# A change to a kernel

A Trainium2 kernel in raw Bass. Each change is traced through the code before it is run; then its result is given, and at the end why.

## The inputs

From the reference program:

~~~python
kernel_name = 'mk_vit_tower_postln_d1_tok_img768_r4_9e1d5a'
~~~

The reference program's inputs, by name, type and shape:

~~~text
x: float32 [16, 3, 64, 64]
L0_tok_W0: float32 [64, 48]
L0_tok_b0: float32 [64]
L0_tok_W1: float32 [64, 192]
L0_tok_b1: float32 [64]
L0_tok_W2: float32 [64, 768]
L0_tok_b2: float32 [64]
L0_tok_Wf: float32 [192, 192]
L0_tok_bf: float32 [192]
L0_tok_idx0: int32 [4096]
L0_tok_idx1: int32 [1024]
L0_tok_idx2: int32 [256]
L0_attn_Wq: float32 [192, 192]
L0_attn_Wk: float32 [192, 192]
L0_attn_Wv: float32 [192, 192]
L0_attn_Wo: float32 [192, 192]
L0_attn_Wg: float32 [192, 192]
L0_attn_lr_weight: float32 [12, 1, 192]
L0_attn_lr_bias: float32 [12, 1]
L0_attn_learnable_token_idx: float32 [16]
L0_attn_norm_weight: float32 [12, 16]
L0_attn_norm_bias: float32 [12, 16]
L0_attn_post_norm_weight: float32 [192]
L0_attn_post_norm_bias: float32 [192]
L0_attn_W1: float32 [12, 16, 64]
L0_attn_b1: float32 [12, 1, 64]
L0_attn_W2: float32 [12, 64, 16]
L0_attn_b2: float32 [12, 1, 16]
L0_ffn_w1: float32 [192, 96]
L0_ffn_b1: float32 [96]
L0_ffn_w2: float32 [96, 8]
L0_ffn_b2: float32 [8]
L0_ffn_down_w: float32 [8, 192, 256]
L0_ffn_down_b: float32 [8, 256]
L0_ffn_up_w: float32 [8, 256, 192]
L0_ffn_gamma: float32 [192]
L0_ffn_beta: float32 [192]
~~~

## The kernel

This version passes the check below. Parts that the changes do not touch are left out, as marked.

~~~python
import numpy as np
import concourse.bass as bass
from concourse import mybir
from contextlib import ExitStack
F32 = mybir.dt.float32
U32 = mybir.dt.uint32
ALU = mybir.AluOpType
ACT = mybir.ActivationFunctionType
AX = mybir.AxisListType.X
P = 128
B, T, W = 16, 256, 192
NH, D, F = 12, 16, 64
MB = 16
NS = T // MB
BH = P // MB
NU = NS * B // BH
WB = W - P
GP, CH, EMB = 16, 3, 64
SIDES = (64, 32, 16)
DIN = tuple(CH * (64 // s) ** 2 for s in SIDES)
# ... lines 21 to 23 left out
BANK = 512
NBANK = 8
EPS_INNER, EPS_LN, EPS_GATE = 1e-6, 1e-5, 1e-8
GELU_C, GELU_A, GELU_D = 0.79788456, 0.044715, 0.1070322243
def bcast(ap, axis, n):
    ap = ap.unsqueeze(axis)
    shape = list(ap.shape)
    shape[axis] = n
    return ap.broadcast_to(shape)
def rsqrt_steps(tag):
    return [f"{tag}eps", f"{tag}half", f"{tag}seed"] + [f"{tag}newton{k}" for k in range(9)]
def rsqrt(nc, step, own, y, a, x, var, eps, tag):
    V = nc.vector
# ... lines 37 to 60 left out
def tokenizer(nc, A, hT, LR, ident):
# ... lines 62 to 75 left out
    with ExitStack() as ctx:
        sb = lambda name, shape, dt=F32: ctx.enter_context(nc.sbuf_tensor(name, shape, dt))
        sem = lambda name: ctx.enter_context(nc.semaphore(name))
# ... lines 79 to 83 left out
        G2 = sb("G2", [T2, GP * B * DIN[2]])
# ... lines 85 to 87 left out
        X2T = sb("X2T", [K2, GP // 2, B * T2])
# ... lines 89 to 103 left out
        HA = sb("HA", [P, 2, BANK])
        HB = sb("HB", [WB + 1, 2, BANK])
        LE = sb("LE", [NH, NCOL])
        bank = [ctx.enter_context(nc.psum_tensor(f"tok_bank{i}", [P, BANK], F32)) for i in range(NBANK)]
        idx_loaded, weights_loaded = sem("tok_idx_loaded"), sem("tok_weights_loaded")
        gathered = [sem(f"gathered{i}") for i in range(3)]
        filled, act_emptied, dve_emptied = sem("tok_filled"), sem("tok_act_emptied"), sem("tok_dve_emptied")
        padded, levels_done, ones_set = sem("tok_padded"), sem("tok_levels_done"), sem("tok_ones_set")
        h_stored, lr_steps = [sem("h_stored0"), sem("h_stored1")], sem("lr_steps")
        emptied = {"act": act_emptied, "dve": dve_emptied}
        NLOAD = 16
        with nc.Block() as block:
            @block.sync
            def _(sp):
# ... lines 118 to 130 left out
                for dst, src in loads:
                    sp.dma_start(dst, src).then_inc(weights_loaded, 16)
                for i in range(NS // 2):
                    sp.wait_ge(act_emptied, emptied_by[J_H + 3 * i])
                    sp.dma_start(hT[4 * i:4 * i + 4, 0:P, :].rearrange("u f k -> f u k"),
                                 HA[:, i % 2, :].rearrange("p (u k) -> p u k", u=4)).then_inc(h_stored[i % 2], 16)
# ... lines 137 to 147 stand in the diff
                nc.gpsimd.memset(HB[WB:WB + 1, :, :], 1.0).then_inc(ones_set, 1)
                pool.wait_ge(idx_loaded, 48)
                for g in range(GP):
                    n1, n2 = B * DIN[1], B * DIN[2]
                    nc.gpsimd.indirect_dma_start(
                        G1[:, g * n1:(g + 1) * n1], None, A["x1"],
                        bass.IndirectOffsetOnAxis(idx1[:, g:g + 1], 0)).then_inc(gathered[1], 16)
                    nc.gpsimd.indirect_dma_start(
                        G2[:, g * n2:(g + 1) * n2], None, A["x2"],
                        bass.IndirectOffsetOnAxis(idx2[:, g:g + 1], 0)).then_inc(gathered[2], 16)
                for j in range(2 * GP):
                    n0 = B * DIN[0]
                    nc.gpsimd.indirect_dma_start(
                        G0[:, j * n0:(j + 1) * n0], None, A["x0"],
                        bass.IndirectOffsetOnAxis(idx0[:, j:j + 1], 0)).then_inc(gathered[0], 16)
# ... lines 163 to 258 left out
            def _(dve):
# ... lines 260 to 275 left out
                nc.vector.tensor_tensor(D1[EMB:P], Y1[EMB:P, :, 1:T1 + 2], Y1[EMB:P, :, 0:T1 + 1],
                                        ALU.subtract).then_inc(padded, 1)
                nc.vector.tensor_tensor(D2[:], Y2[:, :, 1:T2 + 2], Y2[:, :, 0:T2 + 1], ALU.subtract).then_inc(padded, 1)
                dve.wait_ge(padded, 6)
                for Y, Df, rows, t, out in ((Y1, D1, slice(EMB, P), T1, YA), (Y2, D2, slice(0, EMB), T2, YB)):
                    R = T // t
                    o = out[rows, :].rearrange("p (b k r) -> p b k r", b=B, r=R)
                    for r in range(R):
                        w = (r + 0.5) / R - 0.5
                        first = 0 if w < 0 else 1
# ... lines 286 to 289 left out
                for i in range(NS // 2):
                    k = J_H + 3 * i + 1
                    if i >= 2:
                        dve.wait_ge(h_stored[i % 2], 32 * (i // 2))
                    dve.wait_ge(filled, k + 1)
                    nc.vector.tensor_copy(HB[0:WB, i % 2, :], bank[k % NBANK][0:WB, :]).then_inc(dve_emptied, 1)
                dve.wait_ge(filled, J_LR + 1)
                nc.vector.tensor_scalar(LR[:], bank[J_LR % NBANK][:, 0:NU * NH], float(D), float(D),
                                        ALU.mult, ALU.add).then_inc(lr_steps, 1)
# ... lines 299 to 307 stand in the diff
PADDED = SLOTS + [None] * (-NJ % 4)
# ... lines 309 to 321 stand in the diff
        return ACT_STEPS.index(job) + 1
    return DVE_STEPS.index(DVE_OF.get(job, job)) + 1
def scan(nc, A, hT, attn, q_dram, LR, ident):
    with ExitStack() as ctx:
        sb = lambda name, shape: ctx.enter_context(nc.sbuf_tensor(name, shape, F32))
        two = lambda name, shape: [sb(f"{name}_{i}", shape) for i in range(2)]
        sem = lambda name: ctx.enter_context(nc.semaphore(name))
        HD, HF, HP = NH * D, NH * F, NH * P
        block_mask = sb("block_mask", [P, P])
# ... lines 331 to 333 left out
        half_last = sb("half_last", [P, 2])
        recip = sb("recip", [P, MB])
        lnw, lnb, lnw2 = sb("lnw", [P, HD]), sb("lnb", [P, HD]), sb("lnw2", [P, HD])
        WqkvA, WqkvB = sb("WqkvA", [P, 3 * W]), sb("WqkvB", [WB, 3 * W])
        w2_small = sb("w2_small", [P, NH // 2, D])
        W1s = two("W1s", [P, HF])
        b1s = two("b1s", [P, HF])
        W2s = two("W2s", [P, HP // 2])
        W2T = two("W2T", [P, HF])
        b2s = two("b2s", [P, HD])
        hA, hB = two("hA", [P, P]), two("hB", [WB, P])
        QKV = sb("QKV", [P, 3 * W])
        K_bd, Q_bd = two("K_bd", [P, HP]), sb("Q_bd", [P, HP])
        KT, QT = sb("KT", [P, HP]), two("QT", [P, HP])
        M1T, M2T = two("M1T", [P, HP]), sb("M2T", [P, HP])
        target, tt = two("target", [P, HD]), sb("tt", [P, HD])
# ... lines 350 to 358 stand in the diff
        G1 = sb("G1v", [P, HF])
        out = two("scan_out", [P, HD])
        bank = [ctx.enter_context(nc.psum_tensor(f"scan_bank{i}", [P, BANK], F32)) for i in range(NBANK)]
        consts_loaded, consts_made, state_made = sem("consts_loaded"), sem("consts_made"), sem("state_made")
# ... lines 363 to 369 stand in the diff
            def __init__(self, i, c):
                self.i, self.c = i, c
                self.n, self.u, self.p = c % 2, (c - 1) % 2, c % 2
            def at(self, each, k, back=0):
                const = each * (self.c - back) + k
                return const if isinstance(self.i, int) else self.i * (2 * each) + const
        def bank_of(s, job):
            return bank[(s.c * NP + SLOT_OF[job]) % NBANK]
        def act_at(s, name, back=0):
            return s.at(per["act"], ACT_STEPS.index(name) + 1, back)
        def dve_at(s, name, back=0):
            return s.at(per["dve"], DVE_STEPS.index(name) + 1, back)
        def pool_at(s, name, back=0):
            return s.at(per["pool"], POOL_STEPS.index(name) + 1, back)
        def pe_at(s, job, back=0):
            return s.at(NJ, SLOTS.index(job) + 1, back)
        def steps(eng, first, body, last, sign_off=None):
            first(Step(0, 0))
            with eng.Fori(0, NU // 2) as i:
                body(Step(i, 1))
                body(Step(i, 2))
            last(Step(0, NU + 1))
        head = lambda ap, h, n: ap[:, h * n:(h + 1) * n]
        SPLIT = [(0, 2, 4, 6), (1, 3, 5, 7), (8, 10), (9, 11)]
        PLACE = {h: n for n, h in enumerate(h for hs in SPLIT for h in hs)}
        rows_of = lambda h: slice(F * (h % 2), F * (h % 2) + F)
        heads4 = lambda ap: ap.rearrange("p (h n) -> p h n", n=P)
        def split_view(ap, k):
            part = ap[:, 0:8 * P] if k < 2 else ap[:, 8 * P:]
            return part.rearrange("p (h two n) -> p two h n", two=2, n=P)[:, k % 2]
        def split_bank(pb, k):
            return pb[:, 0:len(SPLIT[k]) * P].rearrange("p (h n) -> p h n", n=P)
        def split_mask(m, k):
            return bcast(m[:, :], 1, len(SPLIT[k]))
        with nc.Block() as block:
            @block.sync
            def _(sp):
# ... lines 407 to 418 left out
                assert len(loads) == 14 + 2 * BH
                for dst, src in loads:
                    sp.dma_start(dst, src).then_inc(consts_loaded, 16)
# ... lines 422 to 451 stand in the diff
                def free(s, job):
                    step, slot = PREV[SLOT_OF[job]]
                    prev = PADDED[slot]
                    r = READER[prev]
# ... lines 456 to 467 stand in the diff
                        q = nc.tensor.transpose(head(pb, m, P), head(src, h, P), ident[:])
                    q.then_inc(pe_filled, 1)
                def kq(s):
                    pe.wait_ge(pool_done, pool_at(s, "k_bd"))
                    for k in range(3):
                        transposes(s, "kqT", k, K_bd[s.n], range(4 * k, 4 * k + 4))
                    pe.wait_ge(pool_done, pool_at(s, "q_bd"))
                    for k in range(3):
                        transposes(s, "kqT", 3 + k, Q_bd, range(4 * k, 4 * k + 4))
                def w2T(s):
                    transposes(s, "w2T", 0, W2s[s.p], range(4))
                    transposes(s, "w2T", 1, W2s[s.p], range(4, 6))
                def m1(s):
                    pe.wait_ge(act_done, act_at(s, "kqT5"))
                    for k in range(3):
                        pb = free(s, f"m1{k}")
                        for m in range(4):
# ... lines 485 to 490 stand in the diff
                        for m, h in enumerate(hs):
                            q = product(head(pb, m, F), h)
                        q.then_inc(pe_filled, 1)
                def xbT(s):
                    pe.wait_ge(act_done, act_at(s, "gelu_b", 1))
                    transposes(s, "xbT", 0, X2b, range(4))
                    transposes(s, "xbT", 1, X2b, range(4, 6))
                def split_jobs(s, job, product):
                    for k in range(4):
                        pb = free(s, f"{job}{k}")
                        for m, h in enumerate(SPLIT[k]):
                            q = product(head(pb, m, P), h)
                        q.then_inc(pe_filled, 1)
# ... lines 504 to 510 stand in the diff
                        nc.tensor.matmul(o, head(XbT[rows_of(h)], h // 2, P), head(W2s[s.p][rows_of(h)], h // 2, P),
                                         start=True, stop=False)
                        return nc.tensor.matmul(o, head(M2T, PLACE[h], P), head(G2bd[s.p], h, P), start=False, stop=True)
                    split_jobs(s, "z2b", product)
                def w2(s):
                    for k, qs in enumerate((range(4), range(4, 6))):
# ... lines 517 to 523 left out
                            q = nc.tensor.matmul(pb[:, 2 * P:2 * P + HD], neg_last[:], G2[s.p][:], start=True, stop=True)
                        q.then_inc(pe_filled, 1)
                def skip(s, a, b=None):
# ... lines 527 to 562 stand in the diff
                        return nc.tensor.matmul(o, head(M1T[s.u], h, P), head(G1, h, F), start=False, stop=True)
                    by64(s, "z1b", product)
                    by64(s, "w1", lambda o, h: nc.tensor.matmul(o, head(K_bd[s.u], h, P), head(G1, h, F), start=True, stop=True))
                    for k, c in enumerate((slice(0, BANK), slice(BANK, HF))):
                        pb = free(s, f"b1{k}")
# ... lines 568 to 581 stand in the diff
                def skip(s, a, b=None):
                    act.wait_ge(act_done, s.at(per["act"], ACT_STEPS.index(a)))
                    act.sem_inc(act_done, (ACT_STEPS.index(b) if b else len(ACT_STEPS)) - ACT_STEPS.index(a))
                def evac(s, job, dst, width=BANK, **kw):
# ... lines 586 to 594 stand in the diff
                    for k in range(3):
                        evac(s, f"kqT{k}", KT[:, k * BANK:(k + 1) * BANK])
                    for k in range(3):
                        evac(s, f"kqT{3 + k}", QT[s.n][:, k * BANK:(k + 1) * BANK])
# ... lines 599 to 651 stand in the diff
                    dve.wait_ge(dve_done, s.at(per["dve"], DVE_STEPS.index(a)))
                    dve.sem_inc(dve_done, (DVE_STEPS.index(b) if b else len(DVE_STEPS)) - DVE_STEPS.index(a))
                def own(s, name):
                    dve.wait_ge(dve_done, dve_at(s, name))
                def step(ins):
                    ins.then_inc(dve_done, 1)
                V = nc.vector
                by_head = lambda ap: ap.rearrange("p (h d) -> p h d", h=NH)
                stat = lambda k: bcast(st[:, k, :], 2, D)
                def halves(s, job, emit):
# ... lines 662 to 669 stand in the diff
                                                    split_bank(bank_of(s, f"attn{k}"), k), 1.0,
                                                    split_mask(neg_tril, k), ALU.add, ALU.mult))
                def diagonal(s, job, fold, dst, b2):
                    for k in range(4):
                        dve.wait_ge(pe_filled, pe_at(s, f"{job}{k}"))
                        step(V.tensor_tensor(split_view(Zm[:], k), split_bank(bank_of(s, f"{job}{k}"), k),
                                             split_mask(block_mask, k), ALU.mult))
                    own(s, f"{job}3")
# ... lines 678 to 712 stand in the diff
                    own(s, "mean")
                    step(V.scalar_tensor_tensor(by_head(zc[:]), stat(0), -1.0 / D, by_head(z[:]), ALU.mult, ALU.add))
                    own(s, "center")
# ... lines 716 to 725 left out
                    dve.wait_ge(pool_done, pool_at(s, "t2", 1))
# ... lines 727 to 730 left out
                    own(s, "gx_xh")
                    step(V.tensor_reduce(st[:, 4, :], by_head(zs[:]), AX, ALU.add))
# ... lines 733 to 765 stand in the diff
                    ins.then_inc(consts_made, 1)
                    made[0] += 1
# ... lines 768 to 776 left out
                V.tensor_scalar(neg_last[:], block_mask[:], half_last[:, 1:2], None, ALU.mult).then_inc(state_made, 1)
                for k in range(2):
# ... lines 779 to 785 stand in the diff
GU = 4
NG = NU // GU
GPE = ["gate0", "gate1", "oT0", "oT1", "h0", "h1", "hT0", "hT1"]
# ... lines 789 to 802 left out
class Group:
    def __init__(self, i, c):
        self.i, self.c = i, c
    def at(self, names, name, back=0):
        each = len(names)
        return self.i * (2 * each) + each * (self.c + 1 - back) + names.index(name) + 1
    def row(self, n, first=0):
# ... lines 810 to 814 left out
def layer_norm(nc, step, own, src, dst, stats, mv, rs, eps, tag):
    V = nc.vector
# ... lines 817 to 819 left out
    mean2, diff, m2, var = (mv[:, k, :] for k in range(4))
# ... lines 821 to 834 left out
def attention_out(nc, A, hT, attn, q_dram, h2_dram, H2TA, H2TB, ident):
    with ExitStack() as ctx:
        sb = lambda name, shape: ctx.enter_context(nc.sbuf_tensor(name, shape, F32))
        two = lambda name, shape: [sb(f"{name}_{i}", shape) for i in range(2)]
        sem = lambda name: ctx.enter_context(nc.semaphore(name))
# ... lines 840 to 842 left out
        lnw, lnb = sb("lnw3", [P, W]), sb("lnb3", [P, W])
        O, Qr, hA, hB = two("O", [P, GU, W]), two("Qr", [P, GU, W]), two("ghA", [P, GU, P]), two("ghB", [WB, GU, P])
        sq, ist = sb("sq3", [P, GU, W]), sb("ist", [P, 5, GU * NH])
# ... lines 846 to 849 left out
        bank = [ctx.enter_context(nc.psum_tensor(f"out_bank{i}", [P, BANK], F32)) for i in range(NBANK)]
# ... lines 851 to 853 left out
        pe_filled, act_done, dve_done = sem("o_pe_filled"), sem("o_act_done"), sem("o_dve_done")
        bank_of = {name: bank[k] for k, name in enumerate(GPE)}
# ... lines 856 to 869 left out
                def body(s):
                    store(s)
                    sp.wait_ge(pe_filled, s.at(GPE, "h1"))
                    load(s, 2)
# ... lines 874 to 933 left out
                def body(s):
                    def evac(name, dst, src, func=ACT.Copy):
                        act.wait_ge(pe_filled, s.at(GPE, name))
                        nc.scalar.activation(dst, src, func).then_inc(act_done, 1)
                    act.wait_ge(dve_done, s.at(GDVE, "gated", 1))
                    for k in range(2):
                        evac(f"gate{k}", gate[:, 2 * k:2 * k + 2, :], unit_pair(bank_of[f"gate{k}"]), ACT.Gelu_apprx_tanh)
                    evac("oT0", oTA[:], bank_of["oT0"][:, :])
                    evac("oT1", oTB[:], bank_of["oT1"][0:WB, :])
                    evac("hT0", H2TA[:, s.row(P)], bank_of["hT0"][:, :])
                    evac("hT1", H2TB[0:WB, s.row(P)], bank_of["hT1"][0:WB, :])
# ... lines 945 to 987 left out
def experts(nc, A, out_dram, h2_dram, H2TA, H2TB):
    with ExitStack() as ctx:
        sb = lambda name, shape: ctx.enter_context(nc.sbuf_tensor(name, shape, F32))
        two = lambda name, shape: [sb(f"{name}_{i}", shape) for i in range(2)]
        sem = lambda name: ctx.enter_context(nc.semaphore(name))
# ... lines 993 to 1005 left out
        bank = [ctx.enter_context(nc.psum_tensor(f"moe_bank{i}", [P, BANK], F32)) for i in range(NBANK)]
        router_loaded, weights_loaded, ones_set = sem("router_loaded"), sem("moe_weights_loaded"), sem("moe_ones_set")
        in_loaded = [sem("h2_loaded0"), sem("h2_loaded1")]
        out_stored = [sem("y_stored0"), sem("y_stored1")]
        r_filled, r_act, r_dve = sem("router_filled"), sem("router_act"), sem("router_dve")
        pe_filled, act_done, dve_done = sem("m_pe_filled"), sem("m_act_done"), sem("m_dve_done")
        z_bank = lambda c: bank[c % 4]
        y_bank = lambda e, k: bank[4 + 2 * (e % 2) + k]
        with nc.Block() as block:
# ... lines 1015 to 1103 left out
            def _(act):
# ... lines 1105 to 1110 left out
                def body(s):
                    for c in range(EC):
                        act.wait_ge(pe_filled, s.at(MPE, f"z{c}"))
                        prev = c // 2 - 2
                        act.wait_ge(pe_filled, s.at(MPE, f"y{prev}_1") if prev >= 0 else s.at(MPE, f"y{prev + E}_1", 1))
                        nc.scalar.activation(Z[:, c % 4, :], z_bank(c)[:, :], ACT.Gelu).then_inc(act_done, 1)
                groups(act, body)
            @block.vector
            def _(dve):
# ... lines 1120 to 1151 left out
                dve.sem_inc(dve_done, len(MDVE))
                def body(s):
                    step = lambda ins: ins.then_inc(dve_done, 1)
                    own = lambda name: dve.wait_ge(dve_done, s.at(MDVE, name))
                    a, h = acc[s.c], h2[s.c]
                    dve.wait_ge(in_loaded[s.c], s.i * 16 + 16)
                    dve.wait_ge(out_stored[s.c], s.i * 16 + 16)
                    for e in range(E):
                        for j in range(GU):
                            if j % 2 == 0:
                                dve.wait_ge(pe_filled, s.at(MPE, f"y{e}_{j // 2}"))
# ... lines 1163 to 1174 left out
                    step(V.tensor_tensor(a[:], a[:], h[:], ALU.add))
                    own("residual")
                    layer_norm(nc, step, own, one, one, stats, mv, rs, EPS_LN, "f_")
# ... lines 1178 to 1186 stand in the diff
        with nc.sbuf_tensor("LR", [P, NU * NH], F32) as LR:
            tokenizer(nc, A, hT, LR, ident)
            scan(nc, A, hT, attn, q_dram, LR, ident)
# ... lines 1190 to 1236 left out
~~~

## The check

Each version is built for the chip and then run in the instruction-level simulator with its race detector on. The run must end, and the outputs must be finite and agree with the reference within bounds. A version can fail by a data race, a semaphore race, a deadlock, NaN or inf, wrong values, a read of memory that it has not written, or a refusal by the build. The simulator fills memory that was never written with NaN and refuses most reads of bytes that still belong to an earlier tile. The race detector takes semaphore waits and drains, with what follows from them, as order. Queue order serves between TensorE's matmuls and transposes, except in the row-tile case below; on another engine it does not order a compute instruction's write after an earlier compute instruction's read, whatever the distance. It also counts as data races, when nothing orders them, two engines on one PSUM bank and 32-partition quadrant, reads included; two matmuls from different row tiles of one tiling mode into one bank and quadrant; and two Pool instructions in which different Q7 cores both read or both write the same 16 partitions, the cores being counted from each operand's start partition. A wait on an engine's compute instruction covers its earlier compute instructions. Most reads of SBUF or PSUM bytes last written under another tensor's name are refused, padding included.

## Change 1, to the kernel above

~~~diff
--- before.py
+++ after.py
@@ -137,11 +137,11 @@
                     sp.wait_ge(dve_emptied, emptied_by[J_H + 3 * i + 1])
                     sp.dma_start(hT[4 * i:4 * i + 4, P:W, :].rearrange("u f k -> f u k"),
                                  HB[0:WB, i % 2, :].rearrange("p (u k) -> p u k", u=4)).then_inc(h_stored[i % 2], 16)
-                for u in range(2):
-                    sp.dma_start(hT[NU + u, 0:P, :], HA[:, 1, u * P:(u + 1) * P]).then_inc(h_stored[u], 16)
-                    sp.dma_start(hT[NU + u, P:W, :], HB[0:WB, 1, u * P:(u + 1) * P]).then_inc(h_stored[u], 16)
-                for u in range(2):
-                    sp.wait_ge(h_stored[u], 16 * (NS // 2 + 2))
+                for u in range(SPARE):
+                    sp.dma_start(hT[NU + u, 0:P, :], HA[:, 1, u * P:(u + 1) * P]).then_inc(h_stored[u % 2], 16)
+                    sp.dma_start(hT[NU + u, P:W, :], HB[0:WB, 1, u * P:(u + 1) * P]).then_inc(h_stored[u % 2], 16)
+                for k in range(2):
+                    sp.wait_ge(h_stored[k], 16 * (NS // 2) + 32 * len(range(k, SPARE, 2)))
             @block.gpsimd
             def _(pool):
                 nc.gpsimd.memset(YB[WB:WB + 1, :], 1.0).then_inc(ones_set, 1)
@@ -299,9 +299,10 @@
                 dve.wait_ge(lr_steps, 1)
                 nc.vector.reciprocal(LR[:], LR[:]).then_inc(lr_steps, 1)
                 dve.wait_ge(lr_steps, 2)
-JOBS = [("z1", 2, "dve"), ("proj", 2, "act"), ("xbT", 2, "act"), ("attn", 4, "dve"), ("xT", 2, "act"),
-        ("z2", 4, "dve"), ("z2b", 4, "dve"), ("w2", 2, "dve"), ("kqT", 6, "act"), ("w2T", 2, "act"),
-        ("gT", 3, "act"), ("gx", 2, "dve"), ("m1", 3, "dve"), ("z1b", 2, "dve"), ("w1", 2, "dve"), ("b1", 2, "dve")]
+SPARE = 3
+JOBS = [("xT", 2, "act"), ("xbT", 2, "act"), ("attn", 4, "dve"), ("z2", 4, "dve"), ("z2b", 4, "act"), ("w2", 2, "dve"),
+        ("kqT", 6, "act"), ("w2T", 2, "act"), ("m1", 3, "dve"), ("gT", 3, "act"), ("gx", 2, "dve"), ("z1", 2, "dve"),
+        ("proj", 2, "act"), ("z1b", 2, "dve"), ("w1", 2, "dve"), ("b1", 2, "dve")]
 SLOTS = [f"{n}{i}" for n, k, _ in JOBS for i in range(k)]
 READER = {f"{n}{i}": r for n, k, r in JOBS for i in range(k)}
 NJ = len(SLOTS)
@@ -309,13 +310,14 @@
 NP = len(PADDED)
 SLOT_OF = {s: i for i, s in enumerate(PADDED) if s}
 PREV = previous_jobs([READER[s] if s else None for s in PADDED])
-ACT_STEPS = ["sq", "proj0", "proj1", "tanh", "xbT0", "xbT1", "xT0", "xT1"] + [f"kqT{i}" for i in range(6)] + \
-            ["w2T0", "w2T1", "gT0", "gT1", "gT2", "gelu_b"]
-DVE_STEPS = (["z10", "z11", "cube", "arg", "attn0", "attn1", "attn2", "attn3", "x2", "da", "db", "dc", "dgelu"]
-             + ["z20", "z21", "z22", "z23", "z2_fold", "z2_bias", "mean", "center", "square", "var"] + rsqrt_steps("r_") + ["xhat", "gxh0", "gxh", "s1", "gx_xh", "s2", "lr_rstd", "s2_xh", "sub1", "sub2", "g2", "g2_bd"]
-             + ["z2b0", "z2b1", "z2b2", "z2b3", "zb_fold", "out"]
-             + ["w20", "w21", "b2", "gx0", "gx1", "m10", "m11", "m12", "z1b0", "z1b1", "w10", "w11", "b10", "b11"])
-POOL_STEPS = ["k_bd", "q_bd", "t0", "t1", "t2"]
+ACT_STEPS = (["xT0", "xT1", "xbT0", "xbT1", "z2b0", "z2b1", "z2b2", "z2b3"] + [f"kqT{i}" for i in range(6)]
+             + ["w2T0", "w2T1", "gT0", "gT1", "gT2", "sq", "proj0", "proj1", "tanh", "gelu_b"])
+DVE_STEPS = (["da", "db", "dc", "attn0", "attn1", "dgelu", "attn2", "attn3"]
+             + ["z20", "z21", "z22", "z23", "z2_fold", "z2_bias", "mean", "center", "square", "var"] + rsqrt_steps("r_")
+             + ["xhat", "gxh0", "gxh", "s1", "gx_xh", "s2", "lr_rstd", "w20", "w21", "b2", "s2_xh", "sub1", "sub2", "g2"]
+             + ["m10", "m11", "m12", "gx0", "gx1", "z10", "z11", "cube", "arg"]
+             + ["z1b0", "z1b1", "x2", "w10", "w11", "b10", "b11"])
+POOL_STEPS = ["k_bd", "q_bd", "t0", "t1", "t2", "b2_copy", "g2_bd", "zb_mask", "zb_half", "zb_quarter", "zb_fold", "out"]
 DVE_OF = {"w21": "b2"}
 def count_of(engine, job):
     if engine == "act":
@@ -350,9 +352,9 @@
         x, x_sq, arg, th = sb("x", [P, HF]), sb("x_sq", [P, HF]), sb("arg", [P, HF]), sb("th", [P, HF])
         tmp, dg = sb("tmp", [P, HF]), sb("dg", [P, HF])
         X2 = two("X2", [P, HF])
-        X2T, XbT = sb("X2Tr", [P, HF]), sb("XbT", [P, HF])
+        X2T, XbT = two("X2Tr", [P, HF]), sb("XbT", [P, HF])
         xb, X2b = sb("xb", [P, HF]), sb("X2b", [P, HF])
-        Zm = sb("Zm", [P, HP])
+        Zm, Zb, b2_copy = sb("Zm", [P, HP]), sb("Zb", [P, HP]), sb("b2_copy", [P, HD])
         z, zc, zs, xh, g = sb("z", [P, HD]), sb("zc", [P, HD]), sb("zs", [P, HD]), sb("xh", [P, HD]), sb("g", [P, HD])
         st = sb("st", [P, 8, NH])
         G2, G2bd, GT = two("G2v", [P, HD]), two("G2bd", [P, HP]), sb("GT", [P, HP])
@@ -363,7 +365,7 @@
         pe_filled, act_done, dve_done, pool_done = sem("pe_filled"), sem("act_done"), sem("dve_done"), sem("pool_done")
         h_loaded = [sem("h_loaded0"), sem("h_loaded1")]
         out_stored = [sem("out_stored0"), sem("out_stored1")]
-        q_stored = sem("q_stored")
+        q_stored, first_projected, first_copied = sem("q_stored"), sem("first_projected"), sem("first_copied")
         done = {"act": act_done, "dve": dve_done}
         per = {"act": len(ACT_STEPS), "dve": len(DVE_STEPS), "pool": len(POOL_STEPS), "pe": NJ}
         class Step:
@@ -422,30 +424,35 @@
                 def load_h(row, par):
                     sp.dma_start(hA[par][:], hT[row, 0:P, :].rearrange("u f k -> (u f) k")).then_inc(h_loaded[par], 16)
                     sp.dma_start(hB[par][:], hT[row, P:W, :].rearrange("u f k -> (u f) k")).then_inc(h_loaded[par], 16)
-                def store_q(s, row):
-                    sp.wait_ge(act_done, act_at(s, "proj1"))
+                def store_q(row):
                     sp.dma_start(q_dram[row, :, :].rearrange("u p k -> (u p) k"), QKV[:, 0:W]).then_inc(q_stored, 16)
                 def first(s):
                     for par in range(2):
                         sp.sem_inc(out_stored[par], 16)
                     load_h(slice(0, 1), 0)
                     load_h(slice(1, 2), 1)
-                    store_q(s, slice(0, 1))
+                    sp.wait_ge(first_projected, 2)
+                    load_h(slice(2, 3), 0)
+                    sp.wait_ge(first_copied, 2)
+                    store_q(slice(0, 1))
+                    sp.wait_ge(act_done, act_at(s, "proj1"))
+                    store_q(slice(1, 2))
                 def body(s):
                     sp.wait_ge(pe_filled, pe_at(s, "proj1", 1))
-                    load_h(bass.ds(s.i * 2 + (s.c + 1), 1), 1 - s.n)
-                    store_q(s, bass.ds(s.i * 2 + s.c, 1))
-                    sp.wait_ge(dve_done, dve_at(s, "out"))
+                    load_h(bass.ds(s.i * 2 + (s.c + 2), 1), s.n)
+                    sp.wait_ge(act_done, act_at(s, "proj1"))
+                    store_q(bass.ds(s.i * 2 + (s.c + 1), 1))
+                    sp.wait_ge(pool_done, pool_at(s, "out"))
                     sp.dma_start(attn[bass.ds(s.i * 2 + (s.c - 1), 1), :, :].rearrange("u p k -> (u p) k"),
                                  out[s.p][:]).then_inc(out_stored[s.p], 16)
                 def last(s):
-                    sp.wait_ge(dve_done, dve_at(s, "out"))
+                    sp.wait_ge(pool_done, pool_at(s, "out"))
                     sp.dma_start(attn[NU, :, :], out[s.p][:]).then_inc(out_stored[s.p], 16)
-                    sp.wait_ge(q_stored, 16 * (NU + 1))
+                    sp.wait_ge(q_stored, 16 * (NU + 2))
                     sp.wait_ge(out_stored[0], 16 * (NU // 2 + 1))
                     sp.wait_ge(out_stored[1], 16 * (NU // 2 + 2))
                     for par in range(2):
-                        sp.wait_ge(h_loaded[par], 32 * (NU // 2 + 1))
+                        sp.wait_ge(h_loaded[par], 32 * len(range(par, NU + SPARE, 2)))
                 steps(sp, first, body, last)
             @block.tensor
             def _(pe):
@@ -456,12 +463,14 @@
                     if not (isinstance(s.i, int) and s.c + step < 0):
                         pe.wait_ge(done[r], s.at(per[r], count_of(r, prev), -step))
                     return bank_of(s, job)
+                def projection(pb, k, par):
+                    c = slice(k * 288, (k + 1) * 288)
+                    nc.tensor.matmul(pb[:, 0:288], hA[par][:], WqkvA[:, c], start=True, stop=False)
+                    return nc.tensor.matmul(pb[:, 0:288], hB[par][:], WqkvB[:, c], start=False, stop=True)
                 def proj(s):
-                    pe.wait_ge(h_loaded[s.n], s.i * 32 + 32 * (s.c // 2 + 1))
+                    pe.wait_ge(h_loaded[1 - s.n], s.i * 32 + 32 * ((s.c + 1) // 2 + 1))
                     for k in range(2):
-                        pb, c = free(s, f"proj{k}"), slice(k * 288, (k + 1) * 288)
-                        nc.tensor.matmul(pb[:, 0:288], hA[s.n][:], WqkvA[:, c], start=True, stop=False)
-                        nc.tensor.matmul(pb[:, 0:288], hB[s.n][:], WqkvB[:, c], start=False, stop=True).then_inc(pe_filled, 1)
+                        projection(free(s, f"proj{k}"), k, 1 - s.n).then_inc(pe_filled, 1)
                 def transposes(s, job, k, src, blocks):
                     pb = free(s, f"{job}{k}")
                     for m, h in enumerate(blocks):
@@ -485,6 +494,10 @@
                             h = 4 * k + m
                             q = nc.tensor.matmul(head(pb, m, P), head(KT, h, P), head(QT[s.n], h, P), start=True, stop=True)
                         q.then_inc(pe_filled, 1)
+                def z1(s):
+                    if not (isinstance(s.i, int) and s.c == 0):
+                        pe.wait_ge(dve_done, dve_at(s, "w11", 1))
+                    by64(s, "z1", lambda o, h: nc.tensor.matmul(o, head(KT, h, P), head(W1s[s.n], h, F), start=True, stop=True))
                 def by64(s, job, product):
                     for k, hs in enumerate((range(8), range(8, 12))):
                         pb = free(s, f"{job}{k}")
@@ -504,7 +517,7 @@
                 def attn2(s):
                     pe.wait_ge(act_done, act_at(s, "xbT1"))
                     split_jobs(s, "attn", lambda o, h: nc.tensor.matmul(
-                        o, head(X2T[rows_of(h)], h // 2, P), head(XbT[rows_of(h)], h // 2, P), start=True, stop=True))
+                        o, head(X2T[s.p][rows_of(h)], h // 2, P), head(XbT[rows_of(h)], h // 2, P), start=True, stop=True))
                 def z2b(s):
                     pe.wait_ge(dve_done, dve_at(s, "attn3"))
                     def product(o, h):
@@ -527,36 +540,35 @@
                     pe.wait_ge(pe_filled, s.at(NJ, SLOTS.index(a)))
                     pe.sem_inc(pe_filled, (SLOTS.index(b) if b else NJ) - SLOTS.index(a))
                 def first(s):
-                    skip(s, "z10", "proj0")
-                    proj(s)
-                    skip(s, "xbT0", "kqT0")
+                    skip(s, "xT0", "kqT0")
                     kq(s)
                     w2T(s)
-                    skip(s, "gT0", "m10")
                     m1(s)
+                    skip(s, "gT0", "z10")
+                    z1(s)
+                    proj(s)
                     skip(s, "z1b0")
                 def body(s):
-                    by64(s, "z1", lambda o, h: nc.tensor.matmul(o, head(KT, h, P), head(W1s[s.u], h, F), start=True, stop=True))
-                    proj(s)
+                    pe.wait_ge(dve_done, dve_at(s, "x2", 1))
+                    transposes(s, "xT", 0, X2[s.u], range(4))
+                    transposes(s, "xT", 1, X2[s.u], range(4, 6))
                     xbT(s)
                     attn2(s)
-                    pe.wait_ge(dve_done, dve_at(s, "x2"))
-                    transposes(s, "xT", 0, X2[s.u], range(4))
-                    transposes(s, "xT", 1, X2[s.u], range(4, 6))
-                    pe.wait_ge(act_done, act_at(s, "xT1"))
                     split_jobs(s, "z2", lambda o, h: nc.tensor.matmul(
-                        o, head(X2T[rows_of(h)], h // 2, P), head(W2s[s.u][rows_of(h)], h // 2, P), start=True, stop=True))
+                        o, head(X2T[s.u][rows_of(h)], h // 2, P), head(W2s[s.u][rows_of(h)], h // 2, P), start=True, stop=True))
                     z2b(s)
                     w2(s)
                     kq(s)
                     pe.wait_ge(dve_done, dve_at(s, "w21"))
                     w2T(s)
-                    pe.wait_ge(dve_done, dve_at(s, "g2_bd"))
+                    m1(s)
+                    pe.wait_ge(pool_done, pool_at(s, "g2_bd"))
                     for k in range(3):
                         transposes(s, "gT", k, G2bd[s.u], range(4 * k, 4 * k + 4))
                     pe.wait_ge(act_done, act_at(s, "gT2"))
                     by64(s, "gx", lambda o, h: nc.tensor.matmul(o, head(GT, h, P), head(W2T[s.u], h, F), start=True, stop=True))
-                    m1(s)
+                    z1(s)
+                    proj(s)
                     pe.wait_ge(dve_done, dve_at(s, "gx1"))
                     def product(o, h):
                         nc.tensor.matmul(o, head(QT[s.u], h, P), head(W1s[s.u], h, F), start=True, stop=False)
@@ -568,14 +580,18 @@
                         nc.tensor.matmul(pb[:, 0:c.stop - c.start], neg_last[:], G1[:, c],
                                          start=True, stop=True).then_inc(pe_filled, 1)
                 def last(s):
-                    skip(s, "z10", "xbT0")
+                    skip(s, "xT0", "xbT0")
                     xbT(s)
                     attn2(s)
-                    skip(s, "xT0", "z2b0")
+                    skip(s, "z20", "z2b0")
                     z2b(s)
                 pe.wait_ge(consts_loaded, 16 * (14 + 2 * BH))
                 pe.wait_ge(consts_made, 5)
                 pe.wait_ge(state_made, 9)
+                pe.wait_ge(h_loaded[0], 32)
+                for k in range(2):
+                    projection(bank[k], k, 0).then_inc(first_projected, 1)
+                pe.wait_ge(first_copied, 2)
                 steps(pe, first, body, last)
             @block.scalar
             def _(act):
@@ -586,9 +602,8 @@
                     act.wait_ge(pe_filled, pe_at(s, job))
                     nc.scalar.activation(dst, bank_of(s, job)[:, 0:width], ACT.Copy, **kw).then_inc(act_done, 1)
                 def proj(s):
-                    if s.c > 0:
-                        act.wait_ge(pool_done, pool_at(s, "t2", 1))
-                        act.wait_ge(q_stored, s.at(16, 0))
+                    act.wait_ge(pool_done, pool_at(s, "t2"))
+                    act.wait_ge(q_stored, s.at(16, 1))
                     for k in range(2):
                         evac(s, f"proj{k}", QKV[:, k * 288:(k + 1) * 288], 288)
                 def kq(s):
@@ -599,53 +614,103 @@
                 def wide(s, job, dst, **kw):
                     evac(s, f"{job}0", dst[:, 0:BANK], **kw)
                     evac(s, f"{job}1", dst[:, BANK:HF], HF - BANK, **kw)
-                def first(s):
-                    skip(s, "sq", "proj0")
-                    proj(s)
-                    skip(s, "tanh", "kqT0")
-                    kq(s)
-                    wide(s, "w2T", W2T[s.p])
-                    skip(s, "gT0")
-                def body(s):
+                def first_layer(s):
                     act.wait_ge(dve_done, dve_at(s, "z11"))
                     nc.scalar.activation(x_sq[:], x[:], ACT.Square).then_inc(act_done, 1)
                     proj(s)
                     act.wait_ge(dve_done, dve_at(s, "arg"))
                     nc.scalar.activation(th[:], arg[:], ACT.Tanh, scale=GELU_C).then_inc(act_done, 1)
+                def z2b(s):
+                    if not (isinstance(s.i, int) and s.c == 1):
+                        act.wait_ge(pool_done, pool_at(s, "zb_mask", 1))
+                    for k in range(4):
+                        act.wait_ge(pe_filled, pe_at(s, f"z2b{k}"))
+                        nc.scalar.activation(split_view(Zb[:], k), split_bank(bank_of(s, f"z2b{k}"), k),
+                                             ACT.Copy).then_inc(act_done, 1)
+                def first(s):
+                    skip(s, "xT0", "kqT0")
+                    kq(s)
+                    wide(s, "w2T", W2T[s.p])
+                    skip(s, "gT0", "sq")
+                    first_layer(s)
+                    skip(s, "gelu_b")
+                def body(s):
+                    wide(s, "xT", X2T[s.u], scale=0.5)
                     wide(s, "xbT", XbT)
-                    wide(s, "xT", X2T, scale=0.5)
+                    z2b(s)
                     kq(s)
                     wide(s, "w2T", W2T[s.p])
                     for k in range(3):
                         evac(s, f"gT{k}", GT[:, k * BANK:(k + 1) * BANK])
+                    first_layer(s)
                     act.wait_ge(dve_done, dve_at(s, "z1b1"))
                     nc.scalar.activation(X2b[:], xb[:], ACT.Gelu_apprx_tanh).then_inc(act_done, 1)
                 def last(s):
-                    skip(s, "sq", "xbT0")
+                    skip(s, "xT0", "xbT0")
                     wide(s, "xbT", XbT)
-                    skip(s, "xT0")
+                    z2b(s)
+                for k in range(2):
+                    act.wait_ge(first_projected, k + 1)
+                    nc.scalar.activation(QKV[:, k * 288:(k + 1) * 288], bank[k][:, 0:288], ACT.Copy).then_inc(first_copied, 1)
                 steps(act, first, body, last)
             @block.gpsimd
             def _(pool):
+                TT = nc.gpsimd.tensor_tensor
+                def skip(s, a, b=None):
+                    pool.wait_ge(pool_done, s.at(per["pool"], POOL_STEPS.index(a)))
+                    pool.sem_inc(pool_done, (POOL_STEPS.index(b) if b else len(POOL_STEPS)) - POOL_STEPS.index(a))
+                def step(ins):
+                    ins.then_inc(pool_done, 1)
+                def masked(dst, src):
+                    step(TT(dst[:].rearrange("p (h b d) -> p h b d", h=NH, b=BH),
+                            bcast(src.rearrange("p (h d) -> p h d", h=NH), 2, BH),
+                            bcast(block_mask[:].rearrange("p (b d) -> p b d", b=BH), 1, NH), ALU.mult))
+                def inputs(s):
+                    Q, K, V = (QKV[:, k * W:(k + 1) * W] for k in range(3))
+                    masked(K_bd[s.n], K)
+                    masked(Q_bd, Q)
+                    step(TT(tt[:], K, V, ALU.subtract))
+                    pool.wait_ge(pool_done, pool_at(s, "t0"))
+                    step(TT(tt[:], tt[:], lnb[:], ALU.add))
+                    pool.wait_ge(pool_done, pool_at(s, "t1"))
+                    step(TT(target[s.n][:], tt[:], lnw[:], ALU.mult))
+                def output(s):
+                    pool.wait_ge(act_done, act_at(s, "z2b3"))
+                    step(TT(Zb[:].rearrange("p (h n) -> p h n", n=P), Zb[:].rearrange("p (h n) -> p h n", n=P),
+                            bcast(block_mask[:, :], 1, NH), ALU.mult))
+                    by_image = Zb[:].rearrange("p (h b d) -> p h b d", h=NH, b=BH)
+                    n = BH
+                    for name in ("zb_mask", "zb_half", "zb_quarter"):
+                        pool.wait_ge(pool_done, pool_at(s, name))
+                        n //= 2
+                        if n > 1:
+                            step(TT(by_image[:, :, 0:n], by_image[:, :, 0:n], by_image[:, :, n:2 * n], ALU.add))
+                        else:
+                            step(TT(out[s.p][:].rearrange("p (h d) -> p h d", h=NH), by_image[:, :, 0], by_image[:, :, 1],
+                                    ALU.add))
+                    pool.wait_ge(pool_done, pool_at(s, "zb_fold"))
+                    step(TT(out[s.p][:], out[s.p][:], b2_copy[:], ALU.add))
+                def first(s):
+                    pool.wait_ge(first_copied, 2)
+                    inputs(s)
+                    skip(s, "b2_copy")
                 def body(s):
-                    def masked(dst, src):
-                        return nc.gpsimd.tensor_tensor(
-                            dst[:].rearrange("p (h b d) -> p h b d", h=NH, b=BH),
-                            bcast(src.rearrange("p (h d) -> p h d", h=NH), 2, BH),
-                            bcast(block_mask[:].rearrange("p (b d) -> p b d", b=BH), 1, NH), ALU.mult)
-                    Q, K, V = (QKV[:, k * W:(k + 1) * W] for k in range(3))
-                    pool.wait_ge(act_done, act_at(s, "proj1"))
-                    if s.c >= 1:
-                        pool.wait_ge(pe_filled, pe_at(s, "w11", 1))
-                    masked(K_bd[s.n], K).then_inc(pool_done, 1)
-                    masked(Q_bd, Q).then_inc(pool_done, 1)
-                    nc.gpsimd.tensor_tensor(tt[:], K, V, ALU.subtract).then_inc(pool_done, 1)
-                    pool.wait_ge(pool_done, pool_at(s, "t0"))
-                    nc.gpsimd.tensor_tensor(tt[:], tt[:], lnb[:], ALU.add).then_inc(pool_done, 1)
-                    pool.wait_ge(pool_done, pool_at(s, "t1"))
-                    nc.gpsimd.tensor_tensor(target[s.n][:], tt[:], lnw[:], ALU.mult).then_inc(pool_done, 1)
+                    pool.wait_ge(act_done, act_at(s, "proj1", 1))
+                    pool.wait_ge(pe_filled, pe_at(s, "w11", 1))
+                    inputs(s)
+                    step(nc.gpsimd.tensor_copy(b2_copy[:], b2s[s.p][:]))
+                    pool.wait_ge(dve_done, dve_at(s, "g2"))
+                    masked(G2bd[s.u], G2[s.u][:])
+                    pool.wait_ge(out_stored[s.p], s.i * 16 + 16)
+                    output(s)
+                def last(s):
+                    skip(s, "k_bd", "b2_copy")
+                    step(nc.gpsimd.tensor_copy(b2_copy[:], b2s[s.p][:]))
+                    skip(s, "g2_bd", "zb_mask")
+                    pool.wait_ge(out_stored[s.p], 16 * (NU // 2 + 1))
+                    output(s)
                 pool.wait_ge(consts_loaded, 16 * (14 + 2 * BH))
-                steps(pool, body, body, lambda s: None)
+                steps(pool, first, body, last)
             @block.vector
             def _(dve):
                 def skip(s, a, b=None):
@@ -662,8 +727,8 @@
                     for k, c in enumerate((slice(0, BANK), slice(BANK, HF))):
                         dve.wait_ge(pe_filled, pe_at(s, f"{job}{k}"))
                         step(emit(c, bank_of(s, f"{job}{k}")[:, 0:c.stop - c.start]))
-                def attention(s):
-                    for k in range(4):
+                def attention(s, banks):
+                    for k in banks:
                         dve.wait_ge(pe_filled, pe_at(s, f"attn{k}"))
                         n0 = PLACE[SPLIT[k][0]] * P
                         step(V.scalar_tensor_tensor(heads4(M2T[:, n0:n0 + len(SPLIT[k]) * P]),
@@ -678,35 +743,39 @@
                     step(V.tensor_reduce(z[:], Zm[:].rearrange("p (h b d) -> p h d b", h=NH, b=BH), AX, ALU.add))
                     own(s, fold)
                     step(V.tensor_tensor(dst, z[:], b2[:], ALU.add))
-                def output(s):
-                    dve.wait_ge(out_stored[s.p], 16 * (NU // 2 + 1) if s.c > NU else s.i * 16 + 16)
-                    diagonal(s, "z2b", "zb_fold", out[s.p][:], b2s[s.p])
                 def first(s):
-                    skip(s, "z10", "m10")
+                    skip(s, "da", "m10")
                     m1(s)
-                    skip(s, "z1b0")
+                    skip(s, "gx0", "z10")
+                    first_layer(s)
+                    skip(s, "z1b0", "x2")
+                    x2(s)
+                    skip(s, "w10")
                 def m1(s):
                     for k in range(3):
                         dve.wait_ge(pe_filled, pe_at(s, f"m1{k}"))
                         step(V.scalar_tensor_tensor(heads4(M1T[s.n][:, k * BANK:(k + 1) * BANK]),
                                                     heads4(bank_of(s, f"m1{k}")[:, :]), 1.0,
                                                     bcast(neg_tril[:, :], 1, 4), ALU.add, ALU.mult))
-                def body(s):
-                    halves(s, "z1", lambda c, pb: V.tensor_tensor(x[:, c], pb, b1s[s.u][:, c], ALU.add))
+                def first_layer(s):
+                    halves(s, "z1", lambda c, pb: V.tensor_tensor(x[:, c], pb, b1s[s.n][:, c], ALU.add))
                     dve.wait_ge(act_done, act_at(s, "sq"))
                     step(V.tensor_scalar(tmp[:], x_sq[:], GELU_A, 1.0, ALU.mult, ALU.add))
                     own(s, "cube")
                     step(V.tensor_tensor(arg[:], tmp[:], x[:], ALU.mult))
-                    attention(s)
+                def x2(s):
                     dve.wait_ge(act_done, act_at(s, "tanh"))
-                    step(V.scalar_tensor_tensor(X2[s.u][:], th[:], 1.0, x[:], ALU.add, ALU.mult))
+                    step(V.scalar_tensor_tensor(X2[s.n][:], th[:], 1.0, x[:], ALU.add, ALU.mult))
+                def body(s):
                     step(V.tensor_scalar(tmp[:], x_sq[:], GELU_D, GELU_C, ALU.mult, ALU.add))
                     own(s, "da")
                     step(V.scalar_tensor_tensor(tmp[:], th[:], 1.0, tmp[:], ALU.subtract, ALU.mult))
                     own(s, "db")
                     step(V.tensor_tensor(tmp[:], tmp[:], X2[s.u][:], ALU.mult))
+                    attention(s, (0, 1))
                     own(s, "dc")
                     step(V.scalar_tensor_tensor(dg[:], th[:], 1.0, tmp[:], ALU.add, ALU.subtract))
+                    attention(s, (2, 3))
                     diagonal(s, "z2", "z2_fold", z[:], b2s[s.u])
                     own(s, "z2_bias")
                     step(V.tensor_reduce(st[:, 0, :], by_head(z[:]), AX, ALU.add))
@@ -733,33 +802,31 @@
                     unit = s.i * (2 * NH) + (s.c - 1) * NH
                     step(V.scalar_tensor_tensor(st[:, 5, :], st[:, 2, :], float(D) ** 0.5, LR[:, bass.ds(unit, NH)],
                                                 ALU.mult, ALU.mult))
-                    own(s, "s2")
+                    halves(s, "w2", lambda c, pb: V.scalar_tensor_tensor(
+                        W2s[s.p][:, c], pb, half_last[:, 0:1], W2s[s.p][:, c], ALU.mult, ALU.add))
+                    dve.wait_ge(pool_done, pool_at(s, "b2_copy"))
+                    step(V.tensor_tensor(b2s[s.p][:], bank_of(s, "w21")[:, 2 * P:2 * P + HD], b2s[s.p][:], ALU.add))
+                    own(s, "lr_rstd")
                     step(V.tensor_tensor(by_head(zc[:]), by_head(xh[:]), stat(4), ALU.mult))
                     step(V.scalar_tensor_tensor(by_head(g[:]), stat(3), -1.0 / D, by_head(g[:]), ALU.mult, ALU.add))
                     own(s, "sub1")
                     step(V.scalar_tensor_tensor(g[:], zc[:], -1.0 / D, g[:], ALU.mult, ALU.add))
                     own(s, "sub2")
                     step(V.tensor_tensor(by_head(G2[s.u][:]), by_head(g[:]), stat(5), ALU.mult))
-                    own(s, "g2")
-                    step(V.tensor_tensor(G2bd[s.u][:].rearrange("p (h b d) -> p h b d", h=NH, b=BH),
-                                         bcast(by_head(G2[s.u][:]), 2, BH),
-                                         bcast(block_mask[:].rearrange("p (b d) -> p b d", b=BH), 1, NH), ALU.mult))
-                    output(s)
-                    halves(s, "w2", lambda c, pb: V.scalar_tensor_tensor(
-                        W2s[s.p][:, c], pb, half_last[:, 0:1], W2s[s.p][:, c], ALU.mult, ALU.add))
-                    step(V.tensor_tensor(b2s[s.p][:], bank_of(s, "w21")[:, 2 * P:2 * P + HD], b2s[s.p][:], ALU.add))
+                    m1(s)
                     halves(s, "gx", lambda c, pb: V.scalar_tensor_tensor(G1[:, c], pb, 0.5, dg[:, c], ALU.mult, ALU.mult))
-                    m1(s)
+                    first_layer(s)
                     dve.wait_ge(act_done, act_at(s, "gelu_b", 1))
                     halves(s, "z1b", lambda c, pb: V.tensor_tensor(xb[:, c], pb, b1s[s.u][:, c], ALU.add))
+                    x2(s)
                     halves(s, "w1", lambda c, pb: V.scalar_tensor_tensor(
                         W1s[s.u][:, c], pb, half_last[:, 1:2], W1s[s.u][:, c], ALU.mult, ALU.add))
                     halves(s, "b1", lambda c, pb: V.tensor_tensor(b1s[s.u][:, c], pb, b1s[s.u][:, c], ALU.add))
                 def last(s):
-                    skip(s, "z10", "attn0")
-                    attention(s)
-                    skip(s, "x2", "z2b0")
-                    output(s)
+                    skip(s, "da", "attn0")
+                    attention(s, (0, 1))
+                    skip(s, "dgelu", "attn2")
+                    attention(s, (2, 3))
                 dve.wait_ge(consts_loaded, 16 * (14 + 2 * BH))
                 made = [0]
                 def make(ins, wait=True):
@@ -779,7 +846,7 @@
                     V.tensor_copy(W2s[k][:].rearrange("p (q b d) -> p q b d", q=NH // 2, b=BH),
                                   bcast(w2_small[:], 2, BH)).then_inc(state_made, 1)
                 V.tensor_tensor(lnw2[:], lnw[:], lnw[:], ALU.mult).then_inc(state_made, 1)
-                for t in (X2T, X2b, X2[1], G2bd[1], G2[1]):
+                for t in (X2T[1], X2b, X2[1], G2bd[1], G2[1]):
                     V.memset(t[:], 0.0).then_inc(state_made, 1)
                 dve.wait_ge(state_made, 9)
                 steps(dve, first, body, last)
@@ -1178,9 +1245,9 @@
                 groups(dve, body)
 def build(nc, A, out):
     dram = lambda name, shape: nc.dram_tensor(name, shape, F32, kind="Internal").ap()
-    hT = dram("hT", (NU + 2, W, P))
+    hT = dram("hT", (NU + SPARE, W, P))
     attn = dram("attn", (NU + 1, P, W))
-    q_dram = dram("q", (NU + 1, P, W))
+    q_dram = dram("q", (NU + 2, P, W))
     h2_dram = dram("h2", (NU, P, W))
     with ExitStack() as ctx:
         ident = ctx.enter_context(nc.sbuf_tensor("ident_sb", [P, P], F32))
~~~

### Trace

1. Hunks in order.
- Tokenizer tail: spare rows 2 to 3, `h_stored` counts.
- `JOBS`: PE slot order; z2b's reader becomes ACT.
- ACT, DVE and POOL step lists: semaphore indices. g2_bd and the z2b fold move to Pool.
- Buffers: `X2T` doubled; new `Zb`, `b2_copy`; new semaphores `first_projected`, `first_copied`.
- SP: h loads and q stores run one row further ahead.
- PE: `projection` prologue, `z1` and `proj` late in the step, `xT` first.
- ACT: `z2b` into `Zb`, `first_layer`.
- Pool: `inputs`, `b2_copy`, `G2bd`, `output`.
- DVE: reordered body, two attention parts, b2 earlier.
- `build`: `hT` NU+3 rows, `q` NU+2 rows.

2. Tokenizer counts. NS=16, B=16, BH=8, so NU=32. Each `h_stored` gets 4 trips of 32 = 128 = 16*(NS//2). Spares: u=0,2 add 64 to semaphore 0, and u=1 adds 32 to semaphore 1. `32 * len(range(k, SPARE, 2))` gives 64 and 32. The source columns reach 384 of 512. Counts agree.

3. h rows. `first` loads rows 0, 1, then 2 after `first_projected` 2. `body` loads row 2i+c+2 into `s.n`; the last is 30+4=34, inside 35 rows. PE at c=0 waits parity 1 for 32 (row 1). At c=1 it waits parity 0 for 32i+64 (row 2i+2), and at c=2 parity 1 for 32i+64 (row 2i+3). Each reload in `body` first waits for `proj1` of the previous step, which read that buffer. The final waits are 32*18 and 32*17 for 35 rows. Correct.

4. q rows. Rows 0 and 1 are stored in `first`, and c=1..32 store rows 2..33: 34 stores, with `16 * (NU + 2)` and 34 DRAM rows. Before ACT overwrites `QKV` with row c+1, the stores of rows 0..c must be finished, which is 16(c+1). The wait is `s.at(16, 1)` = 16c+1. If an increment of 16 lands whole, 16c+1 is reached only by store c. The Trainium skill's DMA page says the 16 arrive one per engine and only the full 16 means all data has moved. So this wait is too weak by that rule: at step 0 it passes at 1 while row 0 may still be read from `QKV`. Whether the simulator splits the increment is not shown, so this is a possible fault.

5. PE slots. The jobs sum to 2+2+4+4+4+2+6+2+3+3+2+2+2+2+2+2 = 44, so NP=44 and two steps advance 88, a multiple of 8. `xT0` (slot 0) follows slot 36 (`proj0`, ACT) of the previous step in its bank; kqT0 (18) follows z22 (10). Step 0 skips: PE adds 18, fills 11 jobs to 29, adds 5 to 34, fills 4 to 38, adds 6 to 44. The prologue uses banks 0 and 1, and PE waits `first_copied` 2 before the steps. `previous_jobs` is not printed.

6. Does z1 read current weights? `z1` at c reads `W1s[c%2]`, last updated at c-1; `dve_at(s, "w11", 1)` closes it. `KT` is covered by `m1`'s wait on kqT5. `b1s[s.n]` is read by DVE after b11 of c-1; `own(s, "da")` at c covers that write.

7. x, th, tmp, X2. `x2` waits for tanh, and ACT's tanh waited for `arg`, so the next `da` may overwrite `tmp`. `th` is rewritten after `arg` of c, past `dgelu`. `x_sq` is rewritten after z11 of c, past `da`. `X2[s.n]` is written after z11, hence after PE's w2 and xT in that step.

8. X2T. At c ACT writes `X2T[(c-1)%2]` and attn2 reads `X2T[c%2]`, the one from c-1. At c=1 that is `X2T[1]`, set by the memset. attn2's wait on xbT1 also covers xT1 for z2. At c=33 it reads `X2T[1]`, written at c=32. Holds.

9. b2_copy. Pool copies `b2s[s.p]` after `inputs`, whose t0 and t1 waits cover the previous `out`, the last reader of `b2_copy`. DVE waits for `b2_copy` before it updates b2s. In `last`, `skip` waits for the previous count first. Ordered.

10. G2bd. Pool writes `G2bd[s.u]` after DVE g2. PE gT waits g2_bd, and z2b in the next step follows in PE order. DVE's next rewrite of that `G2` comes two steps later, behind `b2_copy`, which covers the Pool read. All Pool operands in the scan start at partition 0.

11. Zb, written by ACT and folded by Pool. `output` issues, with counts inside the 12 Pool steps: the mask TT (8, zb_mask), n=4 add (9, zb_half), n=2 add (10, zb_quarter), n=1 add into `out` (11, zb_fold), bias (12, out). The adds 9 and 10 read and write `Zb`, and 11 reads `by_image[:, :, 0]` and `by_image[:, :, 1]`. ACT's guard is `act.wait_ge(pool_done, pool_at(s, "zb_mask", 1))`. At c=2, i=0 this is 12*1+8 = 20, while the last `Zb` read of step 1 is count 23. Is 21..23 ordered before ACT's write by another path?

12. Paths into ACT z2b at c=2. ACT waits PE z2b0, which waits DVE attn3 and PE's attn2. Those rest on x2 of step 1, gelu_b of step 1, and xT and xbT. ACT's `proj` of step 1 waits Pool t2 (count 17) and an older q store. PE's gT of step 1 waits g2_bd (19). DVE waits `b2_copy` of step 1 (18); its wait on `b2_copy` of step 2 comes after attention. SP's wait on `out` of step 1 precedes only that step's `attn` store, the row 4 load and later work; PE at c=2 projects row 3, after z2b anyway. The readers in `free` are only ACT and DVE. No printed path reaches counts 21 to 23.

13. So ACT's `nc.scalar.activation(split_view(Zb[:], k), ...)` at c=2 is unordered with Pool's zb_half, zb_quarter and zb_fold of step 1, a write against reads and writes of the same `Zb` bytes. This repeats every step. At c=1 the previous count was supplied by the skip, so nothing conflicts there.

14. Cycle check. Pool at c waits act proj1 and pe w11 of c-1; PE kq waits k_bd; b2 waits `b2_copy`; output waits z2b3, which does not need g2_bd of c. No cycle. Growth in SBUF is 3072+6144+768 = 9984 bytes; the total cannot be formed from the printed lines.

15. Ranking. The `Zb` overlap lacks an ordering edge on every schedule, so a detector that takes semaphore waits and drains, with what follows from them, as order should report it from the second scan step. The weak `q_stored` threshold matters only if the 16 arrive in parts, and then it is also unsafe `QKV` reuse. The forecast is a data race on `Zb` between ACT and Pool.

Verdict before the run: it fails with a data race (chance of passing: 6 in 100).

### Result

The version failed with a semaphore race.

~~~text
SemaphoreRace: Activation (I-1877) waits for semaphore $125 q_stored >= 1, which can be met part-way through SP (I-890) (incremented it to 16): on hardware the wait may pass before all of it has landed.
~~~

## Trying a fix

Step 4 found it: Activation's `q_stored >= 1` is `s.at(16, 1)` at step 0, while SP's row 0 store raises the count to 16. Stores 0 to c need `s.at(16, 16)`. Steps 11 to 13 found the early `zb_mask` guard on `Zb`; `zb_fold` is its last reader.

~~~diff
--- before.py
+++ after.py
@@ -604,5 +604,5 @@
                 def proj(s):
                     act.wait_ge(pool_done, pool_at(s, "t2"))
-                    act.wait_ge(q_stored, s.at(16, 1))
+                    act.wait_ge(q_stored, s.at(16, 16))
                     for k in range(2):
                         evac(s, f"proj{k}", QKV[:, k * 288:(k + 1) * 288], 288)
@@ -623,5 +623,5 @@
                 def z2b(s):
                     if not (isinstance(s.i, int) and s.c == 1):
-                        act.wait_ge(pool_done, pool_at(s, "zb_mask", 1))
+                        act.wait_ge(pool_done, pool_at(s, "zb_fold", 1))
                     for k in range(4):
                         act.wait_ge(pe_filled, pe_at(s, f"z2b{k}"))
~~~

The new count is 16(c+1), exactly the stores of rows 0 to c; row c+1 is stored only after `proj1` of step c, so nothing deadlocks. The `Zb` wait becomes 12(c-1)+11, which covers the last read, and Pool's fold of the earlier step depends on no later `z2b`. At step 1 the skip's 12 meets 11. The remaining risk is a second fault in the reordered steps, or one resting on left-out lines; the printed reuse of the other buffers appears ordered. Chance of passing: 82 in 100.

The patched version passed the check.

The run confirms that the two changed waits together satisfy the check; it was not a run on a chip. The patch cures both faults and adds no more order than needed: ACT gives up only its wait part-way through a store and the overlap of its `Zb` writes with Pool's folds of the step before. The `zb_fold` line was not run alone, so its need rests on the printed lines. No further place shows in them.

## Why change 1 failed

The rule that decides the case is in the message and in the Trainium skill's DMA page: a wait on a DMA's semaphore orders data only at the full count, since up to 16 engines finish independently. The replaced call `s.at(16, 0)`, used for c > 0, gave 16c, a whole multiple. It matched the old schedule, where ACT wrote row c at step c. The new schedule runs one row ahead.

For `Zb`, a reuse guard has to cover the last instruction that reads the buffer. Before the change DVE folded z2b in `Zm`, so ACT and Pool shared no such buffer.

A chip could be harmed: `QKV[:, 0:W]` could be overwritten while engines still read it for the store. The intervening work on ACT makes that dependent on timing, and no run on a chip shows it.

The trace in hindsight. Step 4 found the exact wait and the correct target, 16(c+1), but left it as "a possible fault". Step 15 then said it "matters only if the 16 arrive in parts", although the page cited in step 4 says that they do. The kind of race was also missed: a threshold of 1 against a single increment of 16 is a wait met part-way, whatever happens to `QKV`.

The order was printed too. ACT reaches `proj` in `first_layer` at step 0. The `Zb` conflict of steps 11 to 13 needs `z2b` at step 2, so the weak `q_stored` wait is met first on ACT's queue.

The `Zb` finding stands on the printed lines: `pool_at(s, "zb_mask", 1)` is 20 at step 2, while the last read of `Zb` is count 23. The failing run did not report it. The patched version does not have it, since `"zb_fold"` gives 12 + 11 = 23. No run with only the `q_stored` line repaired is shown.

To carry over. When a change moves a wait on a DMA semaphore to another step of a pipeline, compute its threshold at the first trip and require a whole multiple of 16 that counts every transfer still using the buffer. When it splits a job into several in-place steps, check that the reuse guard covers the last one that reads the buffer.
